# A change to a kernel

A Trainium2 kernel in raw Bass. Each change is traced through the code before it is run; then its result is given, and at the end why.

## The inputs

From the reference program:

~~~python
kernel_name = 'mk_conv_attn_hybrid_d2_conv_nchw512_r2_014330'
~~~

The reference program's inputs, by name, type and shape:

~~~text
x: float32 [8, 256, 32, 32]
L0_conv_gamma: float32 [1, 256, 1, 1]
L0_conv_w_qkv: float32 [768, 256]
L0_conv_w_out: float32 [256, 256]
L0_conv_cpb_w0: float32 [64, 2]
L0_conv_cpb_b0: float32 [64]
L0_conv_cpb_w1: float32 [64, 64]
L0_conv_cpb_b1: float32 [64]
L0_conv_cpb_w2: float32 [8, 64]
L0_conv_cpb_b2: float32 [8]
L1_attn_W: float32 [256, 768]
L1_attn_b: float32 [768]
L1_ffn_gate_weight: float32 [1, 256, 8]
L1_ffn_experts: float32 [8, 256, 256]
~~~

## The kernel

This version passes the check below. Parts that the changes do not touch are left out, as marked.

~~~python
import concourse.bass as bass
from concourse import mybir
from contextlib import ExitStack
def build(nc, x, gamma, wqkv, wout, w1q, b1cols, b1v, gatew, experts, relt, cw0, cb0, cw1, cb1, cw2, cb2,
          ident, rot, etab, out):
    F32, F16, U32 = mybir.dt.float32, mybir.dt.float16, mybir.dt.uint32
    ALU = mybir.AluOpType
    ACT = mybir.ActivationFunctionType
    AX = mybir.AxisListType
    B, C, N = x.shape
    P = 128
    KT = C // P
    NT = N // P
    H, D = 8, C // 8
# ... lines 15 to 20 left out
    E = gatew.shape[1]
    M = N // E
    WS = 64.0
    W1S = 16.0
    QS = float(D) ** -0.5
    CH = 512
    NC = N // CH
# ... lines 28 to 33 left out
    KTU = NT
# ... lines 35 to 37 left out
    edram = nc.dram_tensor("rel_embedding_halves", [2 * D, N], F16).ap()
    qk_dram = [nc.dram_tensor(f"query_key_halves_{i}", [B, G, (4, 6)[i], P, N], F16).ap() for i in range(2)]
    v_dram = [nc.dram_tensor(f"values_{i}", [B, P, NT, C], F32).ap() for i in range(2)]
    row_dram = [nc.dram_tensor(f"token_rows_{i}", [B // 2 * N, C + 1], F32).ap() for i in range(2)]
    o_dram = nc.dram_tensor("attended_halves", [B, P, 2, KT, N], F16).ap()
    x1_dram = nc.dram_tensor("tokens_after_first", [B, P, KT, N], F32).ap()
    t_dram = nc.dram_tensor("tokens_after_attention", [B, P, KT, N], F32).ap()
    ctx = ExitStack()
    with ctx:
        def sb(name, shape, dt):
            return ctx.enter_context(nc.sbuf_tensor(name, shape, dt))
        def sem(name):
            return ctx.enter_context(nc.semaphore(name))
# ... lines 51 to 54 left out
        gates = sb("gates", [P, B * NT * E], F32)
        idf = sb("idf", [P, P], F32)
# ... lines 57 to 63 left out
        PS = ctx.enter_context(nc.psum_tensor("PS", [P, 8, CH], F32))
# ... lines 65 to 73 left out
        with ExitStack() as es:
            def ssem(name):
                return es.enter_context(nc.semaphore(name))
            w_sum = KT * (3 * C + C + 4 * C)
            flat = es.enter_context(nc.sbuf_tensor("set_scratch", [P, 6 * N], F32))
# ... lines 79 to 83 left out
            mirrored = bass.AP(flat, SIDE * SIDE - 1, [[6 * N, H], [-1, SIDE * SIDE]])
            m_high = zf[0:H, 0:SIDE * SIDE].bitcast(F16)[:, 0:SIDE * SIDE]
            m_low = zf[0:H, 0:SIDE * SIDE].bitcast(F16)[:, SIDE * SIDE:2 * SIDE * SIDE]
            e_f = flat[0:D, 4 * N:5 * N]
            e_p = flat[0:D, 5 * N:6 * N].bitcast(F16).rearrange("p (s n) -> p s n", s=2)
# ... lines 89 to 113 left out
            def _(sp):
# ... lines 115 to 117 left out
                sp.dma_start(idf[:], ident).then_inc(cst_in, 16)
# ... lines 119 to 135 left out
                for n in range(BP):
                    sp.dma_start(bass.AP(wdram.tensor, n * HR * W, [[W, HR], [H * SIDE * W, W], [1, W]]),
                                 bass.AP(tdram.tensor, n * HR * SIDE + W - 1, [[SIDE, HR], [-1, W], [1, W]])
# ... lines 139 to 143 left out
            def centre_weights(pe, j):
# ... lines 145 to 152 left out
                for k_ in range(KT):
                    last = nc.tensor.matmul(PS[:, 4 + j % 4, 0:cols.stop - cols.start], cen[:, int(k_ != k), :], st[:, k_, cols],
# ... lines 155 to 157 left out
            def _(pe):
                pe.wait_ge(net_in, 7 * 16)
                for layer, (w_, src, rows) in enumerate(((c_w0, rel, 64), (c_w1, h0, 64), (c_w2, h1, H))):
                    for c in range(NR):
# ... lines 162 to 166 left out
                        nc.tensor.matmul(PS[0:rows, n % 4, 0:RC], w_, src[:, c * RC:(c + 1) * RC],
# ... lines 168 to 171 left out
            def _(act):
                for layer, (dst, b_, rows) in enumerate(((h0, c_b0, 64), (h1, c_b1, 64), (tab, c_b2, H))):
                    for c in range(NR):
                        n = layer * NR + c
                        act.wait_ge(net_mm, n + 1)
                        nc.scalar.activation(dst[:, c * RC:(c + 1) * RC], PS[0:rows, n % 4, 0:RC], ACT.Identity,
                                             bias=b_).then_inc(net_act, 1)
                        j = n - NR
                        if 0 <= j < len(WJ):
                            wd, _, k, cols, scale, _ = WJ[j]
                            act.wait_ge(w_mid, j + 1)
                            nc.scalar.activation(wd[:, 0, k, cols], PS[:, 4 + j % 4, 0:cols.stop - cols.start], ACT.Copy,
# ... lines 184 to 192 left out
                for odd in range(2):
                    for s in range(2):
                        rows = H // 2 * SIDE
                        act.dma_start(turned_bias[(2 * odd + s) * W:(2 * odd + s + 1) * W, :, :].rearrange("p h z -> p (h z)").rearrange(
                            "p (r w) -> p r w", w=W),
                            bass.AP(mdram.tensor, (2 * s + odd) * rows * SIDE, [[1, W], [SIDE, rows], [1, W]])
                            ).then_inc(mir_in, 16)
            @block.gpsimd
            def _(pool):
# ... lines 202 to 206 left out
                nc.gpsimd.tensor_tensor(cen[:, 0, :], idf[:], cen[:, 1, :], ALU.add).then_inc(centring, 1)
            @block.vector
            def _(dve):
                for layer, dst in enumerate((h0, h1)):
                    for c in range(NR):
# ... lines 212 to 214 left out
                        nc.vector.scalar_tensor_tensor(out=v, in0=v, scalar=0.1, in1=v, op0=ALU.mult,
                                                       op1=ALU.max).then_inc(net_dve, 1)
                        if n == NR - 1:
                            dve.wait_ge(g_in, 16)
                            dve.wait_ge(w_in, 16 * len(WL))
                            for k in range(KT):
                                nc.vector.tensor_scalar(WL[0][2][:, k, :], WL[0][2][:, k, :], gam[:, k:k + 1], None,
                                                        ALU.mult).then_inc(g_scaled, 1)
                        j = n - NR
                        if 0 <= j < len(WJ):
                            wd, _, k, cols, scale, _ = WJ[j]
                            dve.wait_ge(w_high, j + 1)
                            nc.vector.scalar_tensor_tensor(
                                out=wd[:, 1, k, cols], in0=PS[:, 4 + j % 4, 0:cols.stop - cols.start], scalar=scale,
                                in1=wd[:, 0, k, cols], op0=ALU.mult, op1=ALU.subtract).then_inc(w_low, 1)
                dve.wait_ge(mir_high, 1)
                nc.vector.tensor_tensor(m_low, mirrored, m_high, ALU.subtract).then_inc(mir_low, 1)
                dve.wait_ge(w_high, len(WJ) + 1)
                nc.vector.scalar_tensor_tensor(out=wout_p[:, 1], in0=WL[1][2], scalar=WS, in1=wout_p[:, 0], op0=ALU.mult,
                                               op1=ALU.subtract)
                dve.wait_ge(e_high, 1)
                nc.vector.scalar_tensor_tensor(out=e_p[:, 1, :], in0=e_f, scalar=W1S, in1=e_p[:, 0, :], op0=ALU.mult,
                                               op1=ALU.subtract).then_inc(e_low, 1)
                dve.wait_ge(cst_in, 48)
                with nc.allow_low_precision(reason="each sum has a single one among zeros"):
                    nc.vector.reduce_sum(eyes[:], bass.AP(idf, W - 1, [[P, P], [-1, W], [W, ROWS]]), AX.X)
                nc.vector.tensor_scalar(bcol[:, 0:4], bcol[:, 0:4], -QS * W1S, None, ALU.mult)
                nc.vector.tensor_scalar(bcol[:, 4:6], bcol[:, 4:6], W1S, None, ALU.mult)
# ... lines 243 to 245 left out
        def batch(dram, b):
            return dram[bass.ds(b, 1)]
        TT = CH // P
        NCH = B * NC
        def token_phase(kind):
            with ExitStack() as es:
                def ssem(name):
                    return es.enter_context(nc.semaphore(f"{name}_{kind}"))
                def tile(name, shape, dt):
                    return es.enter_context(nc.sbuf_tensor(f"{name}_{kind}", shape, dt))
# ... lines 256 to 261 left out
                XR, OR = 4, 3
# ... lines 263 to 272 left out
                if kind == 1:
                    oin = tile("oin", [P, OR, 2, KT, CH], F16)
                    rots = tile("rots", [P, 2, N], F32)
                    tf = tile("tf", [P, 2, 2, CH], F32)
                    rf = tile("rf", [P, 2, CH], F32)
                sems = [ssem(n) for n in ("full", "res", "bn", "agg", "std", "rstd_ok", "scaled", "high", "low", "q_high",
                                          "q_low", "turned", "added", "r_high", "r_low", "vals", "rot_in", "bias_in")]
                (full, res, bn, agg, std, rstd_ok, scaled, high, low, q_high, q_low, turned, added, r_high, r_low, vals,
# ... lines 281 to 303 left out
                def read_out(name):
# ... lines 305 to 311 left out
                    return {"proj": (res, KT * u + m + 1), "tp": (bn, TT * u + 2 * (m + 1)), "bc": (scaled, u + 1),
                            "v": (vals, NV * u + m + 1)}[what]
                def bank(name):
                    return PS[:, at[name] % 8, :]
# ... lines 316 to 319 left out
                with nc.Block() as block:
                    @block.sync
                    def _(sp):
# ... lines 323 to 334 left out
                        def store(u):
# ... lines 336 to 343 left out
                            sp.wait_ge(vals, NV * (u + 1))
                            sp.dma_start(v_dram[kind][b, :, (u % NC) * TT:(u % NC + 1) * TT], vst[:, u % 2]
                                         ).then_inc(v_stored[u % 2], 16)
                        ahead = OR if kind == 1 else XR
                        for u in range(ahead):
# ... lines 349 to 351 left out
                        for u in range(-2, NCH):
# ... lines 353 to 361 left out
                            if u + 2 + ahead - 1 >= ahead and u + 1 + ahead < NCH:
                                load(u + 1 + ahead)
# ... lines 364 to 372 left out
                    def _(pe):
# ... lines 374 to 389 left out
                        for name in order:
# ... lines 391 to 398 left out
                            elif what == "tp":
# ... lines 400 to 403 left out
                                for t in range(2):
                                    for k in range(KT):
                                        tok = slice((2 * m + t) * P, (2 * m + t + 1) * P)
                                        last = nc.tensor.transpose(ps[:, t * C + k * P:t * C + (k + 1) * P],
                                                                   xin[:, u % XR, k, tok], idf[:])
                            elif what == "bc":
                                pe.wait_ge(rstd_ok, u + 1)
                                for t in range(TT):
                                    last = nc.tensor.matmul(ps[:, t * P:(t + 1) * P], rs[:, u % 2, t:t + 1].broadcast_to([P, P]),
                                                            idf[:], start=True, stop=True)
# ... lines 414 to 425 left out
                    def _(act):
# ... lines 427 to 439 left out
                        for name in order:
# ... lines 441 to 458 left out
                            elif what == "v" and kind == 0:
# ... lines 460 to 462 left out
                                nc.scalar.activation(vst[:, u % 2, 2 * m:2 * m + 2, :].rearrange("p t c -> p (t c)"),
                                                     bank(name), ACT.Copy, scale=1.0 / SC).then_inc(vals, 1)
# ... lines 465 to 469 left out
                    def _(pool):
                        def split(c):
                            pool.wait_ge(high, c + 1)
                            nc.gpsimd.tensor_tensor(xl[:, c % 3], xn[:, c % 2], xh[:, c % 3], ALU.subtract).then_inc(low, 1)
                        def add(s):
# ... lines 475 to 477 left out
                            nc.gpsimd.tensor_tensor(rf[:, s % 2, :], tf[:, s % 2, 0, :], tf[:, s % 2, 1, :],
                                                    ALU.add).then_inc(added, 1)
                        def turned_low(u, g):
                            s = u * G + g
                            pool.wait_ge(r_high, s + 1)
                            nc.gpsimd.tensor_tensor(stg[:, u % 2, g, 3, :], rf[:, s % 2, :], stg[:, u % 2, g, 2, :],
                                                    ALU.subtract).then_inc(r_low, 1)
                        for name in order:
# ... lines 486 to 488 left out
                            if kind == 1 and what == "qk":
                                g, w = divmod(m, NQ // G)
                                if w == 1:
                                    add(u * G + g)
# ... lines 493 to 497 left out
                    def _(dve):
# ... lines 499 to 505 left out
                        for name in order:
# ... lines 507 to 510 left out
                            if what == "proj":
                                dve.wait_ge(full, n + 1)
                                dve.wait_ge(loaded[u % XR], 16 * (u // XR + 1))
                                nc.vector.scalar_tensor_tensor(out=xin[:, u % XR, m, :], in0=bank(name), scalar=1.0 / WS,
                                                               in1=xin[:, u % XR, m, :], op0=ALU.mult,
                                                               op1=ALU.add).then_inc(res, 1)
# ... lines 517 to 525 left out
                            elif what == "bc":
# ... lines 527 to 532 left out
                                nc.vector.tensor_tensor(xn[:, u % 2], xin[:, u % XR], bank(name).unsqueeze(1).broadcast_to(
                                    [P, KT, CH]), ALU.mult).then_inc(scaled, 1)
                            elif what == "qk":
# ... lines 536 to 538 left out
                                if kind == 0:
                                    dve.wait_ge(q_high, 2 * s + w + 1)
                                    nc.vector.scalar_tensor_tensor(out=lo, in0=bank(name), scalar=(QS, 1.0)[w] / SC, in1=hi,
                                                                   op0=ALU.mult, op1=ALU.subtract).then_inc(q_low, 1)
                                    continue
                                b_ = bcol[:, w * G + g:w * G + g + 1]
                                if w < 2:
# ... lines 546 to 549 left out
                                    if w == 1:
                                        nc.vector.scalar_tensor_tensor(out=tf[:, s % 2, 1, :], in0=bank(name), scalar=b_,
                                                                       in1=rots[:, 1, tok], op0=ALU.add,
                                                                       op1=ALU.mult).then_inc(turned, 1)
                                if w != 1:
                                    dve.wait_ge(q_high, 2 * s + w // 2 + 1)
                                    nc.vector.scalar_tensor_tensor(out=lo, in0=bank(name), scalar=b_, in1=hi, op0=ALU.add,
                                                                   op1=ALU.subtract).then_inc(q_low, 1)
                                if w == 0:
                                    nc.vector.scalar_tensor_tensor(out=tf[:, s % 2, 0, :], in0=bank(name), scalar=b_,
                                                                   in1=rots[:, 0, tok], op0=ALU.add,
                                                                   op1=ALU.mult).then_inc(turned, 1)
                            elif kind == 1:
# ... lines 563 to 565 left out
                                nc.vector.scalar_tensor_tensor(
                                    out=vst[:, u % 2, 2 * m:2 * m + 2, :], in0=bank(name).rearrange("p (t c) -> p t c", t=2),
                                    scalar=1.0 / SC, in1=bvb[:].unsqueeze(1).broadcast_to([P, 2, C]), op0=ALU.mult,
                                    op1=ALU.add).then_inc(vals, 1)
                reset(sems)
        def attention_first():
            with ExitStack() as es:
                def ssem(name):
                    return es.enter_context(nc.semaphore(f"{name}_af"))
                def tile(name, shape, dt):
                    return es.enter_context(nc.sbuf_tensor(f"{name}_af", shape, dt))
                LEAD = 3 * D
                KS = tile("KS", [P, 2, HG, N], F16)
                QS_ = tile("QS", [P, 2, HG, N], F16)
                KM = tile("KM", [P, 2, N], F16)
                QM = tile("QM", [P, 2, 2, N], F16)
                V = tile("V", [P, 2, NT, C // G], F32)
# ... lines 583 to 591 left out
                max_ps = [PS[:, 2 * i:2 * i + 2, :].rearrange("p a n -> p (a n)") for i in range(2)]
                score_ps = [PS[:, 4 + i, :] for i in range(3)]
                out_ps = PS[:, 7, :]
# ... lines 595 to 609 left out
                def load_group(sp, q, b, g):
                    src = batch(qk_dram[0], b)[:, g].rearrange("a s p n -> (a p) s n")
                    for s, plane in ((0, 2), (1, 0)):
                        into = KM[:, q % 2, 0:CH] if s == 0 else QM[:, q % 2, 0, :]
                        sp.dma_start(into, src[:, plane, 0:CH] if s == 0 else src[:, plane, :]).then_inc(stk[q % 2], 16)
                        for h in range(2):
                            rows, back = slice(h * P // 2, (h + 1) * P // 2), slice((1 - h) * P // 2, (2 - h) * P // 2)
                            into = KM[rows, q % 2, CH:N] if s == 0 else QM[rows, q % 2, 1, :]
                            sp.dma_start(into, src[back, plane, CH:N] if s == 0 else src[back, plane, :]).then_inc(stk[q % 2], 16)
# ... lines 619 to 634 left out
                def max_products(pe, n, u, ms):
                    g, first = queries(u)
                    if ms[0] == MH:
                        pe.wait_ge(max_read, n)
                        nc.tensor.transpose(max_ps[n % 2][0:HG * TT, 0:P], row_min[:], idf[:]).then_inc(max_full, 1)
# ... lines 640 to 651 left out
                def max_reduce(dve, n, u, m):
                    g, first = queries(u)
                    dve.wait_ge(max_full, n + 1)
                    if m < MH:
                        t, j = divmod(m, HG)
                        z = (ZU - W - ROWS * (first // P + t)) * W
                        nc.vector.tensor_tensor_reduce(
                            out=max_ps[n % 2], in0=max_ps[n % 2], in1=bias[:, g * HG + j, z:z + N], scale=-1.0, scalar=3.0e38,
                            op0=ALU.add, op1=ALU.min, accum_out=row_min[:, j * TT + t:j * TT + t + 1]).then_inc(max_read, 1)
# ... lines 661 to 716 left out
                with nc.Fori(0, B // NB) as i_:
                    with nc.Block() as block:
                        @block.sync
                        def _(sp):
# ... lines 721 to 726 left out
                            for u in range(NU):
                                q = u // NC
                                if u % NC == 0:
                                    if q >= 1:
                                        sp.wait_ge(full, u * SU)
                                    load_group(sp, q + 1, (b0 + (q + 1) // G) % B, (q + 1) % G)
                                    if q >= 1:
                                        sp.wait_ge(weighed, u * KTU)
                                    load_values(sp, q + 1, (b0 + (q + 1) // G) % B, (q + 1) % G)
# ... lines 736 to 834 left out
                        def _(pool):
                            def finish(u):
                                pool.wait_ge(taken, u + 1)
                                pool.wait_ge(max_read, job_at[(u, "den")] + 1)
                                nc.gpsimd.tensor_tensor(oS[:, u % 2], oS[:, u % 2], rec[:, u % 2, :], ALU.mult).then_inc(scaled, 1)
# ... lines 840 to 844 left out
                                nc.gpsimd.tensor_tensor(oH[:, 1, :], oS[:, u % 2], oH[:, 0, :],
                                                        ALU.subtract).then_inc(fin, 1)
                            def add_tile(n):
# ... lines 848 to 856 left out
                                nc.gpsimd.tensor_tensor(acc[:, u % 2], so_far, prob[:, n % PR], ALU.add).then_inc(acc_ok, 1)
# ... lines 858 to 877 left out
        def attention_keys_first():
            with ExitStack() as es:
                def ssem(name):
                    return es.enter_context(nc.semaphore(f"{name}_kf"))
                def tile(name, shape, dt):
                    return es.enter_context(nc.sbuf_tensor(f"{name}_kf", shape, dt))
                QHH, KHL, QL, KH1 = range(4)
                LEAD = 2 * D
                stacks = tile("stacks", [P, 2, 4, HG, N], F16)
                V = tile("V", [P, 2, NT, C], F32)
                res_ = tile("res", [P, 2, KT, N], F32)
# ... lines 889 to 898 left out
                max_ps = [PS[:, 2 * i:2 * i + 2, :].rearrange("p a n -> p (a n)") for i in range(2)]
                score_ps = [PS[:, 4 + i, :] for i in range(2)]
                out_ps = PS[:, 6, :]
                den_ps = PS[:, 7, :]
# ... lines 903 to 937 left out
                def max_product(pe, n, u, m):
                    slot, first = queries(u)
                    if m == MH:
                        pe.wait_ge(max_read, n)
                        nc.tensor.transpose(max_ps[n % 2][0:HG * TT, 0:P], row_min[:], idf[:]).then_inc(max_full, 1)
# ... lines 943 to 952 left out
                def max_reduce(dve, n, u, m):
# ... lines 954 to 956 left out
                    else:
                        nc.vector.tensor_scalar(max_row[:, u % 2, :], max_ps[n % 2][0:HG * TT, 0:P], -1.0 / (W1S * W1S), None,
                                                ALU.mult).then_inc(max_read, 1)
# ... lines 960 to 970 left out
                with nc.Block() as block:
                    @block.sync
                    def _(sp):
# ... lines 974 to 980 left out
                        for q in range(2):
                            sp.dma_start(stacks[D:2 * D, q, KH1], edram[0:D, :].unsqueeze(1).broadcast_to([D, HG, N])
# ... lines 983 to 1010 left out
                with nc.Fori(0, B // NB) as i_:
                    with nc.Block() as block:
                        @block.sync
                        def _(sp):
                            b0 = i_ * NB
                            load_residual(sp, 0, b0)
                            for u in range(NU):
                                q, bb = u // NC, u // UB
                                if u % NC == 0:
                                    if q >= 1:
                                        sp.wait_ge(full, u * SU)
                                    load_group(sp, q + 1, (b0 + (q + 1) // G) % B, (q + 1) % G)
                                if u % UB == 0:
                                    if bb >= 1:
                                        sp.wait_ge(weighed, u * KTU)
                                    load_values(sp, bb + 1, (b0 + bb + 1) % B)
# ... lines 1027 to 1121 left out
                        def _(pool):
                            def finish(u):
# ... lines 1124 to 1127 left out
                                nc.gpsimd.tensor_tensor(oN[:], oS[:, u % 2, :], rec[:, u % 2, :], ALU.mult).then_inc(scaled, 1)
# ... lines 1129 to 1131 left out
                                nc.gpsimd.tensor_tensor(r, r, oN[:], ALU.add).then_inc(fin, 1)
                            def add_tile(n):
# ... lines 1134 to 1142 left out
                                nc.gpsimd.tensor_tensor(acc[:, u % 2], so_far, prob[:, n % PR], ALU.add).then_inc(acc_ok, 1)
# ... lines 1144 to 1152 left out
                                if u >= 2:
                                    dve.wait_ge(scaled, u - 1)
                                c = slice(piece * CH // PIECES, (piece + 1) * CH // PIECES)
                                nc.vector.reciprocal(rec[:, u % 2, c], den_ps[:, c]).then_inc(recd, 1)
                            for n in range(NU * KTU + REC + PIECES):
                                if n < NU * KTU:
                                    for u, m in step_jobs[n]:
                                        max_reduce(dve, job_at[(u, m)], u, m)
                                u, piece = n // KTU - 1, n % KTU - REC
                                if u >= 0 and 0 <= piece < PIECES:
                                    reciprocal(u, piece)
                    reset(sems)
        token_phase(0)
        attention_first()
        turned.close()
        token_phase(1)
        attention_keys_first()
        def tail():
            BE, HB_, RW, CHK = B * E, B // 2, C + 1, B * NC
            NF = BE // 2
            NE_ = KT * E * C // CH
            GR, RR, FR, OR = 8, 8, 4, 3
            with ExitStack() as es:
                def ssem(name):
                    return es.enter_context(nc.semaphore(f"{name}_t"))
                def tile(name, shape, dt):
                    return es.enter_context(nc.sbuf_tensor(f"{name}_t", shape, dt))
                EC = E * C
                ex_f = zf[:, 0:KT * EC].rearrange("p (k n) -> p k n", k=KT)
                ex_p = zf[:, KT * EC:2 * KT * EC].bitcast(F16).rearrange("p (s k n) -> p s k n", s=2, k=KT)
                xin = zf[:, 10240:10240 + XR_ * KT * CH].rearrange("p (r k n) -> p r k n", r=XR_, k=KT)
                rows = tile("rows", [P, 3, TT, RW], F32)
                xh = tile("xh", [P, 3, KT, CH], F16)
                xl = tile("xl", [P, 3, KT, CH], F16)
                st6 = tile("st6", [P, 2, TT, 6], F32)
                mv = tile("mv", [P, 2, TT, 2], F32)
                sd = tile("sd", [P, 2, TT], F32)
                lg = tile("lg", [P, 2, TT, E], F32)
                gate_f = tile("gate_f", [P, KT, E], F32)
                one = tile("one", [P, P], F32)
# ... lines 1193 to 1203 stand in the diff
                cf = tile("cf", [P, BE], F32)
                G_ = tile("G", [P, BE, RW], F32)
                R_ = tile("R", [P, RR, RW], F32)
                gh = tile("gh", [P, 3, C], F16)
                gl = tile("gl", [P, 3, C], F16)
                FT_ = tile("FT", [P, FR, TT, RW], F32)
                osb = zf[:, 10240:10240 + OR * KT * CH].rearrange("p (r k n) -> p r k n", r=OR, k=KT)
                (gate_in, ex_in, centring, g_mid, g_high, g_low, turned, copied, bn, agg, std, rstd_ok, high, low, logit,
                 scaled, gated, e_mid, e_high, e_low, prt, tot, ch, g_t, m_t, tk, k_t, fills,
                 idx_ok, tr, gh_ok, gl_ok, cf_ok, mm, r_ok, f_tr, f_act, f_dve) = (ssem(n) for n in (
                     "gate_in", "ex_in", "centring", "g_mid", "g_high", "g_low", "turned", "copied", "bn", "agg", "std",
                     "rstd_ok", "high", "low", "logit", "scaled", "gated", "e_mid", "e_high", "e_low", "prt", "tot", "ch", "g_t", "m_t", "tk", "k_t", "fills", "idx_ok", "tr", "gh_ok",
                     "gl_ok", "cf_ok", "mm", "r_ok", "f_tr", "f_act", "f_dve"))
                loaded = [ssem(f"loaded{i}") for i in range(XR_)]
                row_st = [ssem(f"row_st{i}") for i in range(3)]
                fetched = [ssem(f"fetched{i}") for i in range(GR)]
                put = [ssem(f"put{i}") for i in range(RR)]
                f_in = [ssem(f"f_in{i}") for i in range(FR)]
                f_out = [ssem(f"f_out{i}") for i in range(OR)]
                g4 = gates[:].rearrange("p (b t e) -> p b t e", b=B, t=NT)
                tp = [PS[:, 2 * i:2 * i + 2, :].rearrange("p a n -> p (a n)") for i in range(2)]
                g_ps = [PS[:, 4 + i, :] for i in range(2)]
                def fetch_of(n):
                    return fetched[n % GR], 16 * (n // GR + 1)
                def put_of(n):
                    return put[n % RR], 16 * (n // RR + 1)
                def who(n):
                    h, r = divmod(n, NF)
                    e, bl = divmod(r, HB_)
                    return h, e, (h * HB_ + bl) * E + e
                def half_rows(u):
                    b, h = divmod(u, NC)
                    r0 = (b % HB_) * N + h * CH
                    return row_dram[b // HB_][r0:r0 + CH, :].rearrange("(t p) c -> p t c", p=P)
                def final_at(n):
                    if n == BE + 1:
                        return range((BE - NF - 5) // 4 + 1, CHK)
                    if n >= NF + 5 and (n - NF - 5) % 4 == 0:
                        return [(n - NF - 5) // 4]
                    return []
                with nc.Block() as block:
# ... lines 1245 to 1276 left out
                    def _(pe):
                        pe.wait_ge(gate_in, 16)
                        pe.wait_ge(centring, 2)
                        for m in range(KT):
                            for k in range(KT):
                                last = nc.tensor.matmul(PS[:, 7, m * E:(m + 1) * E], cen[:, int(k != m), :], gate_f[:, k, :],
                                                        start=(k == 0), stop=(k == KT - 1))
                        last.then_inc(g_mid, 1)
                        def centre(j):
                            m, q = j % KT, j // KT
                            if j == 0:
                                pe.wait_ge(ex_in, 16 * KT)
                            if j == 1:
                                pe.wait_ge(g_low, 1)
                            if j >= 2:
                                pe.wait_ge(e_low, j - 1)
                            for k in range(KT):
                                last = nc.tensor.matmul(PS[:, 6 + j % 2, :], cen[:, int(k != m), :],
                                                        ex_f[:, k, q * CH:(q + 1) * CH], start=(k == 0), stop=(k == KT - 1))
                            last.then_inc(e_mid, 1)
                        for s in range(CHK + 2):
                            if s < CHK:
                                pe.wait_ge(loaded[s % XR_], 16 * (s // XR_ + 1))
                                if s >= 2:
                                    pe.wait_ge(copied, s - 1)
                                for t in range(TT):
                                    for k in range(KT):
                                        last = nc.tensor.transpose(tp[s % 2][:, t * C + k * P:t * C + (k + 1) * P],
                                                                   xin[:, s % XR_, k, t * P:(t + 1) * P], idf[:])
                                last.then_inc(turned, 1)
                            u = s - 2
                            if u >= 0:
                                if u == 0:
                                    pe.wait_ge(g_low, 1)
                                pe.wait_ge(low, KT * (u + 1))
                                if u >= 2:
                                    pe.wait_ge(scaled, u - 1)
                                for t in range(TT):
                                    n = 0
                                    for k in range(KT):
                                        for src, w in ((xh, 0), (xh, 1), (xl, 0)):
                                            last = nc.tensor.matmul(g_ps[u % 2][:, t * E:(t + 1) * E],
                                                                    src[:, u % 3, k, t * P:(t + 1) * P], gate_p[:, w, k, :],
                                                                    start=(n == 0), stop=(n == 3 * KT - 1))
                                            n += 1
                                last.then_inc(logit, 1)
                            if s >= 2 and s % 2 == 1 and s // 2 - 1 < NE_:
                                centre(s // 2 - 1)
# ... lines 1325 to 1337 stand in the diff
                                pe.wait_ge(*fetch_of(n))
                                if n >= 2:
                                    pe.wait_ge(gl_ok, n - 1)
                                for k in range(KT):
                                    last = nc.tensor.transpose(PS[:, 2 + n % 2, k * P:(k + 1) * P],
                                                               G_[:, n, k * P:(k + 1) * P], idf[:])
                                last.then_inc(tr, 1)
                            m = n - 1
                            if 0 <= m < BE:
                                e = who(m)[1]
                                if m == 0:
                                    pe.wait_ge(e_low, NE_)
                                pe.wait_ge(gl_ok, m + 1)
                                if m >= 2:
                                    pe.wait_ge(r_ok, m - 1)
                                i = 0
                                for k in range(KT):
                                    for src, w in ((gh, 0), (gh, 1), (gl, 0)):
                                        last = nc.tensor.matmul(PS[:, 4 + m % 2, 0:C], src[:, m % 3, k * P:(k + 1) * P],
                                                                ex_p[:, w, k, e * C:(e + 1) * C], start=(i == 0),
                                                                stop=(i == 3 * KT - 1))
                                        i += 1
                                last.then_inc(mm, 1)
                            for u in final_at(n):
                                pe.wait_ge(f_in[u % FR], 16 * (u // FR + 1))
                                if u >= 2:
                                    pe.wait_ge(f_act, u - 1)
                                    pe.wait_ge(f_dve, u - 1)
                                for k in range(KT):
                                    for t in range(TT):
                                        last = nc.tensor.transpose(PS[:, 6 * (u % 2) + k, t * P:(t + 1) * P],
                                                                   FT_[:, u % FR, t, k * P:(k + 1) * P], idf[:])
                                last.then_inc(f_tr, 1)
                    @block.scalar
                    def _(act):
                        act.wait_ge(g_mid, 1)
                        nc.scalar.activation(gate_p[:, 0], PS[:, 7, 0:KT * E].rearrange("p (k e) -> p k e", k=KT), ACT.Copy,
                                             scale=WS).then_inc(g_high, 1)
                        for s in range(CHK + 2):
                            if s < CHK:
# ... lines 1378 to 1392 left out
                            if s >= 2 and s % 2 == 1 and s // 2 - 1 < NE_:
                                j = s // 2 - 1
                                act.wait_ge(e_mid, j + 1)
                                nc.scalar.activation(ex_p[:, 0, j % KT, j // KT * CH:(j // KT + 1) * CH], PS[:, 6 + j % 2, :],
# ... lines 1397 to 1403 left out
                        for n in range(BE + 2):
                            if n < BE:
# ... lines 1406 to 1408 left out
                                nc.scalar.copy(gh[:, n % 3, :], PS[:, 2 + n % 2, 0:C]).then_inc(gh_ok, 1)
                            for u in final_at(n):
# ... lines 1411 to 1413 left out
                                nc.scalar.copy(osb[:, u % OR, 0, :], PS[:, 6 * (u % 2), :]).then_inc(f_act, 1)
# ... lines 1415 to 1418 left out
                    def _(pool):
                        nc.gpsimd.tensor_tensor(cen[:, 0, :], idf[:], ones[:], ALU.subtract).then_inc(centring, 1)
                        nc.gpsimd.memset(cen[:, 1, :], -1.0 / C).then_inc(centring, 1)
                        nc.gpsimd.memset(one[:], 1.0).then_inc(fills, 1)
                        for b in range(B):
                            nc.gpsimd.memset(boff[:, b * E:(b + 1) * E], float((b % HB_) * N)).then_inc(fills, 1)
                        nc.gpsimd.memset(R_[:], 0.0).then_inc(fills, 1)
                        for u in range(CHK):
# ... lines 1427 to 1429 left out
                            for k in range(KT):
                                nc.gpsimd.tensor_tensor(xl[:, u % 3, k], xin[:, u % XR_, k], xh[:, u % 3, k],
                                                        ALU.subtract).then_inc(low, 1)
                        def fetch(n):
# ... lines 1434 to 1436 left out
                            nc.gpsimd.indirect_dma_start(
                                out=G_[:, n, :], out_offset=None, in_=row_dram[h],
                                in_offset=bass.IndirectOffsetOnAxis(ap=idxT[:, c:c + 1], axis=0),
                                bounds_check=HB_ * N - 1).then_inc(fetched[n % GR], 16)
                        def scatter(n):
# ... lines 1442 to 1445 left out
                            nc.gpsimd.indirect_dma_start(
                                out=row_dram[h], out_offset=bass.IndirectOffsetOnAxis(ap=idxT[:, c:c + 1], axis=0),
                                in_=R_[:, n % RR, :], in_offset=None,
                                bounds_check=HB_ * N - 1).then_inc(put[n % RR], 16)
                        pool.wait_ge(rows_out, 1)
                        pool.wait_ge(idx_ok, 1)
                        for n in range(NF):
                            fetch(n)
                        for n in range(BE):
# ... lines 1455 to 1458 left out
                            if n + NF < BE:
                                fetch(n + NF)
                    @block.vector
                    def _(dve):
                        dve.wait_ge(g_high, 1)
                        nc.vector.scalar_tensor_tensor(out=gate_p[:, 1], in0=PS[:, 7, 0:KT * E].rearrange("p (k e) -> p k e", k=KT),
                                                       scalar=WS, in1=gate_p[:, 0], op0=ALU.mult,
                                                       op1=ALU.subtract).then_inc(g_low, 1)
                        for s in range(CHK + 3):
# ... lines 1468 to 1474 left out
                                    dve.wait_ge(bn, TT * s + t + 1)
                                    nc.vector.bn_aggr(mv[:, s % 2, t, :], st6[:, s % 2, t, :]).then_inc(agg, 1)
                            u = s - 1
                            if 0 <= u < CHK:
                                dve.wait_ge(std, u + 1)
                                nc.vector.reciprocal(rows[:, u % 3, :, C], sd[:, u % 2, :]).then_inc(rstd_ok, 1)
                            u = s - 2
                            if 0 <= u < CHK:
                                dve.wait_ge(logit, u + 1)
                                dve.wait_ge(rstd_ok, u + 1)
                                nc.vector.tensor_tensor(lg[:, u % 2], g_ps[u % 2][:, 0:TT * E].rearrange("p (t e) -> p t e", t=TT),
                                                        rows[:, u % 3, :, C:C + 1].broadcast_to([P, TT, E]),
                                                        ALU.mult).then_inc(scaled, 1)
                                dve.wait_ge(scaled, u + 1)
                                nc.vector.tensor_scalar(gates[:, u * TT * E:(u + 1) * TT * E],
                                                        lg[:, u % 2].rearrange("p t e -> p (t e)"), 1.0 / WS, GATE_EPS,
                                                        ALU.mult, ALU.max).then_inc(gated, 1)
                            if s >= 2 and s % 2 == 1 and s // 2 - 1 < NE_:
                                j = s // 2 - 1
                                cols = slice(j // KT * CH, (j // KT + 1) * CH)
                                dve.wait_ge(e_high, j + 1)
                                nc.vector.scalar_tensor_tensor(out=ex_p[:, 1, j % KT, cols], in0=PS[:, 6 + j % 2, :], scalar=WS,
                                                               in1=ex_p[:, 0, j % KT, cols], op0=ALU.mult,
                                                               op1=ALU.subtract).then_inc(e_low, 1)
                        dve.wait_ge(gated, CHK)
                        chain = [0]
                        def link(ins):
                            chain[0] += 1
                            ins.then_inc(ch, 1)
                            dve.wait_ge(ch, chain[0])
                        p3 = part[:].rearrange("p (b e) -> p b e", b=B)
                        r3 = rcp[:].rearrange("p (b e) -> p b e", b=B)
                        rt = rcp[:].rearrange("p (b t) -> p b t", b=B)
                        pt3 = part[:].rearrange("p (b t) -> p b t", b=B)
                        for n in range(SINKHORN):
                            nc.vector.reduce_sum(p3, g4.rearrange("p b t e -> p b e t"), AX.X).then_inc(prt, 1)
                            dve.wait_ge(tot, n + 1)
                            link(nc.vector.reciprocal(rcp[:], PS[:, 2, 0:BE]))
                            link(nc.vector.tensor_tensor(g4, g4, r3.unsqueeze(2).broadcast_to([P, B, NT, E]), ALU.mult))
# ... lines 1514 to 1534 stand in the diff
                                c = who(n)[2]
                                dve.wait_ge(gh_ok, n + 1)
                                if n >= 3:
                                    dve.wait_ge(mm, n - 2)
                                nc.vector.tensor_tensor(gl[:, n % 3, :], PS[:, 2 + n % 2, 0:C], gh[:, n % 3, :],
                                                        ALU.subtract).then_inc(gl_ok, 1)
                                dve.wait_ge(*fetch_of(n))
                                nc.vector.tensor_scalar(cf[:, n:n + 1], G_[:, n, C:C + 1], valT[:, c:c + 1], 1.0 / WS,
                                                        ALU.mult, ALU.mult).then_inc(cf_ok, 1)
                            m = n - 1
                            if 0 <= m < BE:
                                dve.wait_ge(mm, m + 1)
                                dve.wait_ge(cf_ok, m + 1)
                                if m >= RR:
                                    dve.wait_ge(*put_of(m - RR))
                                nc.vector.scalar_tensor_tensor(out=R_[:, m % RR, 0:C], in0=PS[:, 4 + m % 2, 0:C],
                                                               scalar=cf[:, m:m + 1], in1=G_[:, m, 0:C], op0=ALU.mult,
                                                               op1=ALU.add).then_inc(r_ok, 1)
                            for u in final_at(n):
                                dve.wait_ge(f_tr, u + 1)
                                if u >= OR:
                                    dve.wait_ge(f_out[u % OR], 16 * (u // OR))
                                nc.vector.tensor_copy(osb[:, u % OR, 1, :], PS[:, 6 * (u % 2) + 1, :]).then_inc(f_dve, 1)
        rows_out = sem("rows_out")
        XR_ = 4
        tail()
def kernel(**inputs):
    import numpy as np
    import concourse.bacc as _bacc
    from concourse import mybir as _mybir
    from concourse.bass_utils import run_bass_kernel_spmd as _run
    a = {k: np.asarray(v) for k, v in inputs.items()}
    B, C, HH, WW = a["x"].shape
    N, H = HH * WW, 8
    D = C // H
    con = np.ascontiguousarray
    wqkv = con(a["L0_conv_w_qkv"].T)
    wout = con(a["L0_conv_w_out"].T)
    w1 = a["L1_attn_W"].reshape(C, H, 3, D)
# ... lines 1574 to 1584 left out
    ang = div[:, None] * np.arange(N)[None, :]
# ... lines 1586 to 1589 left out
    data = {
        "x": con(a["x"].reshape(B, C, N)),
# ... lines 1592 to 1603 left out
    out = nc.dram_tensor("out_0", [B, C, N], _mybir.dt.float32, kind="ExternalOutput").ap()
    build(nc, **args, out=out)
    res = _run(nc, [{f"in_{k}": v for k, v in data.items()}], core_ids=[0])
    return res.results[0]["out_0"].reshape(B, C, HH, WW)
~~~

## The check

Each version is built for the chip and then run in the instruction-level simulator with its race detector on. The run must end, and the outputs must be finite and agree with the reference within bounds. A version can fail by a data race, a semaphore race, a deadlock, NaN or inf, wrong values, a read of memory that it has not written, or a refusal by the build. The simulator fills memory that was never written with NaN and refuses most reads of bytes that still belong to an earlier tile. The race detector takes semaphore waits and drains, with what follows from them, as order. Queue order serves between TensorE's matmuls and transposes, except in the row-tile case below; on another engine it does not order a compute instruction's write after an earlier compute instruction's read, whatever the distance. It also counts as data races, when nothing orders them, two engines on one PSUM bank and 32-partition quadrant, reads included; two matmuls from different row tiles of one tiling mode into one bank and quadrant; and two Pool instructions in which different Q7 cores both read or both write the same 16 partitions, the cores being counted from each operand's start partition. A wait on an engine's compute instruction covers its earlier compute instructions. Most reads of SBUF or PSUM bytes last written under another tensor's name are refused, padding included.

## Change 1, to the kernel above

~~~diff
--- before.py
+++ after.py
@@ -1193,11 +1193,14 @@
                 cen = tile("cen", [P, 2, P], F32)
                 part = tile("part", [P, BE], F32)
                 rcp = tile("rcp", [P, BE], F32)
-                gsrc = tile("gsrc", [P, NT, BE], F32)
-                gW = tile("gW", [BE, N], F32)
-                vals = tile("vals", [BE, M], F32)
-                idx = tile("idx", [BE, M], U32)
-                idxf = tile("idxf", [BE, M], F32)
+                gsrc = tile("gsrc", [P, TT, 2 * BE], F32)
+                gW = tile("gW", [2 * BE, CH], F32)
+                vals = tile("vals", [2 * BE, M], F32)
+                idx = tile("idx", [2 * BE, M], U32)
+                idxf = tile("idxf", [2 * BE, M], F32)
+                facing = tile("facing", [2 * BE, M], F32)
+                ahead = tile("ahead", [P, BE], F32)
+                apart = tile("apart", [P, BE], F32)
                 boff = tile("boff", [P, BE], F32)
                 idxT = tile("idxT", [P, BE], U32)
                 valT = tile("valT", [P, BE], F32)
@@ -1325,13 +1328,13 @@
                         for n in range(SINKHORN):
                             pe.wait_ge(prt, n + 1)
                             nc.tensor.matmul(PS[:, 2, 0:BE], one[:], part[:], start=True, stop=True).then_inc(tot, 1)
-                        pe.wait_ge(g_t, 1)
-                        for t in range(NT):
-                            last = nc.tensor.transpose(PS[0:BE, t // 4, (t % 4) * P:(t % 4 + 1) * P], gsrc[:, t, :], idf[:])
+                        pe.wait_ge(g_t, 2)
+                        for t in range(TT):
+                            last = nc.tensor.transpose(PS[:, 0, t * P:(t + 1) * P], gsrc[:, t, :], idf[:])
                         last.then_inc(m_t, 1)
-                        pe.wait_ge(tk, 2)
-                        nc.tensor.transpose(PS[:, 3, 0:BE], idxf[:], idf[0:BE, 0:BE])
-                        nc.tensor.transpose(PS[:, 3, BE:2 * BE], vals[:], idf[0:BE, 0:BE]).then_inc(k_t, 1)
+                        pe.wait_ge(tk, 4)
+                        nc.tensor.transpose(PS[:, 3, 0:2 * BE], idxf[:], idf[:])
+                        nc.tensor.transpose(PS[:, 3, 2 * BE:4 * BE], facing[:], idf[:]).then_inc(k_t, 1)
                         pe.wait_ge(idx_ok, 2)
                         for n in range(BE + 2):
                             if n < BE:
@@ -1514,21 +1517,34 @@
                             link(nc.vector.reduce_sum(pt3, g4, AX.X))
                             link(nc.vector.reciprocal(rt, pt3))
                             link(nc.vector.tensor_tensor(g4, g4, rt.unsqueeze(3).broadcast_to([P, B, NT, E]), ALU.mult))
-                        nc.vector.tensor_copy(gsrc[:].rearrange("p t (b e) -> p t b e", b=B),
-                                              g4.rearrange("p b t e -> p t b e")).then_inc(g_t, 1)
+                        for h in range(2):
+                            nc.vector.tensor_copy(gsrc[:, :, h * BE:(h + 1) * BE].rearrange("p t (b e) -> p t b e", b=B),
+                                                  g4[:, :, h * TT:(h + 1) * TT].rearrange("p b t e -> p t b e")).then_inc(g_t, 1)
                         dve.wait_ge(m_t, 1)
-                        link(nc.vector.tensor_copy(gW[:].rearrange("p (a n) -> p a n", a=2), PS[0:BE, 0:2, :]))
+                        link(nc.vector.tensor_copy(gW[:], PS[:, 0, :]))
                         for r in range(M // 8):
                             top = vals[:, 8 * r:8 * r + 8]
                             link(nc.vector.max(top, gW[:]))
                             link(nc.vector.max_index(idx[:, 8 * r:8 * r + 8], top, gW[:]))
                             if r + 1 < M // 8:
                                 link(nc.vector.match_replace(gW[:], top, gW[:], -1.0))
-                        nc.vector.tensor_copy(idxf[:], idx[:]).then_inc(tk, 2)
+                        def backwards(t_):
+                            return bass.AP(t_, BE * M + M - 1, [[M, BE], [-1, M]])
+                        nc.vector.tensor_copy(idxf[0:BE, :], idx[0:BE, :]).then_inc(tk, 1)
+                        nc.vector.tensor_scalar(idxf[BE:2 * BE, :], backwards(idx), float(CH), None, ALU.add).then_inc(tk, 1)
+                        nc.vector.tensor_copy(facing[0:BE, :], vals[0:BE, :]).then_inc(tk, 1)
+                        nc.vector.tensor_copy(facing[BE:2 * BE, :], backwards(vals)).then_inc(tk, 1)
                         dve.wait_ge(k_t, 1)
                         dve.wait_ge(fills, B + 2)
-                        nc.vector.tensor_tensor(idxT[:], PS[:, 3, 0:BE], boff[:], ALU.add).then_inc(idx_ok, 1)
-                        nc.vector.tensor_copy(valT[:], PS[:, 3, BE:2 * BE]).then_inc(idx_ok, 1)
+                        i_a, i_b, v_a, v_b = (PS[:, 3, n * BE:(n + 1) * BE] for n in range(4))
+                        link(nc.vector.tensor_copy(cf[:], v_b))
+                        link(nc.vector.tensor_tensor(ahead[:], v_a, cf[:], ALU.is_ge))
+                        link(nc.vector.tensor_copy(rcp[:], i_b))
+                        link(nc.vector.tensor_tensor(apart[:], i_a, rcp[:], ALU.subtract))
+                        link(nc.vector.tensor_tensor(boff[:], rcp[:], boff[:], ALU.add))
+                        link(nc.vector.tensor_tensor(apart[:], apart[:], ahead[:], ALU.mult))
+                        nc.vector.tensor_tensor(idxT[:], apart[:], boff[:], ALU.add).then_inc(idx_ok, 1)
+                        nc.vector.tensor_tensor(valT[:], v_a, cf[:], ALU.max).then_inc(idx_ok, 1)
                         dve.wait_ge(idx_ok, 2)
                         for n in range(BE + 2):
                             if n < BE:
~~~

### Trace

1. Hunks in order.
- Tiles: `gsrc` becomes [P, TT, 2\*BE], `gW` [2\*BE, CH]; `vals`, `idx`, `idxf` get 2\*BE rows; `facing`, `ahead`, `apart` are new.
- PE: waits `g_t` 2, makes TT transposes into bank 0 on all partitions, waits `tk` 4, makes two transposes into bank 3 columns 0:2\*BE and 2\*BE:4\*BE, increments `k_t`.
- DVE: two copies to `gsrc`; `gW` from bank 0; the rounds run over 512 columns; four staging instructions (`tk` 1 each); then a merge through `cf`, `rcp`, `ahead`, `apart`, `boff` to `idxT` and `valT`.

2. Sizes. `tp` gives two banks, 1024 columns, to TT\*C with TT = CH/P = 4, so C = 256 and KT = 2. The old copy to `gW` viewed [BE, N] as 2 banks, so N = 1024 and NT = 8. The old transpose of `idxf` [BE, M] filled `PS[:, 3, 0:BE]`, so M = 128 and E = N/M = 8. The new transpose of `gsrc[:, t, :]` writes `PS[:, 0, ...]`, all 128 partitions, so 2\*BE = 128, BE = 64, B = 8. With those values `idf[:]` as identity fits every new transpose: 128 input partitions, 128 by 128.

3. Space. `gsrc` is 4\*128\*4 = 2048 bytes, as was 8\*64\*4. `gW` falls from 4096 to 2048. `facing` adds 512, `ahead` and `apart` 256 each. The net is 1024 bytes less per partition, so no overflow is introduced.

4. `gsrc` filling. For h = 0 the copy reads `g4[:, :, 0:4]` and writes columns 0:64; for h = 1 it reads 4:8 and writes 64:128. Together they write every byte that PE reads. Both operands are partition plus t, b, e: three free dims. `g4` was finished by a `link`, which waits on `ch`. Each copy adds 1 to `g_t`, both on DVE, and PE waits for 2. Covered.

5. Bank 0. Column t\*P+p of row h\*64+be is token h\*512 + t\*128 + p, so row 64+be holds the second half. Could an earlier reader of bank 0 still be running? Bank 0 was `tp[0]`, read by chunk copies. DVE waits `gated` CHK, which follows its own statistics, and `std` CHK. The ACT lines that increment `copied` are among the left-out ones; the old transposes wrote banks 0 and 1 behind the same `g_t` edge. The new partitions 64:128 belong to the same full-height chunk instructions as 0:64, so an order that covers those instructions covers all quadrants. `std` CHK also comes from ACT, and a wait on an engine's compute instruction covers its earlier compute instructions, provided the last copy precedes it. That proviso rests on hidden lines and is not altered here.

6. Selection. `gW[:]` [128, 512] is copied from `PS[:, 0, :]` after `m_t`. Sixteen rounds of 8 give 128 of 512 in descending order; `max`, `max_index` and `match_replace` are each linked. At r = 15, `vals[:, 120:128]` and `idx[:, 120:128]` are written and no replacement follows. All 128 columns have a writer.

7. Is `backwards` a legal operand and does it reach the right bytes? `bass.AP(t_, BE * M + M - 1, [[M, BE], [-1, M]])` starts at element 64\*128 + 127: partition 64, column 127. Dim 0 steps 128, one row of the tensor, over 64 partitions; the later dim steps -1 and ends at column 0. The Trainium skill's SBUF page requires dim 0 to step exactly one row and later dims to remain in the partition; both hold. `mirrored` builds a negative-step operand for VectorE in the same form. Output slices `[BE:2 * BE]` also start at partition 64.

8. Dtype in `tensor_scalar(idxf[BE:2 * BE, :], backwards(idx), float(CH), None, ALU.add)`: a U32 input with an fp32 immediate and F32 output. The VectorE page says that compute is FP32 with integer inputs converted, exact below 2^24; values are 512 to 1023. Legal and exact.

9. Staging order. The four instructions read `idx` and `vals` after linked writers and write disjoint halves of `idxf` and `facing`. Increments reach `tk` 4, all by DVE; PE waits 4. No shortfall, and no second engine raises it.

10. Bank 3 columns: 0:64 index a, 64:128 index b reversed and raised by 512, 128:192 value a, 192:256 value b reversed. `i_a, i_b, v_a, v_b` as n\*64 slices match. DVE waits `k_t`, on the second transpose, which covers the first. No other engine touches bank 3 in between: PE next waits `idx_ok` 2.

11. Does pairing choose the top 128? For two descending lists, max(a[i], b[127-i]) is exactly the set of the largest 128 of both. Rows i change order, but index and value move together, and gather, weight and scatter go row by row. Equality prefers a, the lower token, through `is_ge`. The set is right.

12. Arithmetic. `apart` = i_a - i_b; `boff` = i_b + b offset; `apart` times 0 or 1; the sum is i_a + offset or i_b + offset. Largest is 3\*1024 + 1023, exact, never negative. `valT` is the max, consistent with `ahead`.

13. PSUM inputs. `ahead` has `v_a` with `cf`, `apart` has `i_a` with `rcp`, `valT` has `v_a` with `cf`: one PSUM input each. The PSUM page warns that a second is read as zeros; the copies to `cf` and `rcp` avoid that.

14. Borrowed tiles. `rcp` was last read as `rt` in a linked multiply, so its rewrite is ordered. `boff` is written by Pool memsets; `fills` counts one + 8 + one = B + 2 and DVE waits that before updating it. In-place updates of `boff` and `apart` use identical operands.

15. Could `cf[:, n:n+1]` in the final loop overwrite a pending read? `valT` is the last whole read of `cf`; it raises `idx_ok` to 2, and `dve.wait_ge(idx_ok, 2)` stands before the loop. Closed. The first `cf` copy is linked, so the write-after-write is ordered too.

16. Pool waits `idx_ok` 1 for `idxT`. DVE increments it first on `idxT`, then on `valT`, so value 1 means `idxT`. PE's first write to bank 3, at n = 1, comes after `idx_ok` 2, which covers the bank-3 read in `valT`.

17. Weighing. No fault was found. The riskiest new access is the reversed read of partitions 64:128, closed by its offset `BE * M + M - 1` and step pair; next is the reuse of `cf`, closed by the `idx_ok` 2 wait. What remains open is hidden ACT order around bank 0 and builder checks. The forecast is that the version passes.

Verdict before the run: it passes the check (chance of passing: 86 in 100).

### Result

The version passed the check. It also gave the right result on a Trainium2 chip.

## Why change 1 passed

A near version failed with a data race:

~~~text
RaceCondition: Single-core race (core 0)
WRITE(idxT_t) without proper synchronization with prior op READ(idxT_t) that updates fetched0_t to 16, but this WRITE only waited on fetched0_t >= 0 since its last clear or decrement (48 increments before that are not counted).
Prior Instruction I-34561 :  PL DMACopy out=[dt.float32@G_t_set:[[16448, 128], [1, 257]]] in=[dt.float32@token_rows_0_set:[[257, 4096], [1, 257]], dt.uint32@idxT_t_set:[[64, 128], [1, 1]], R[Pool_val_4095_34559]] queue=qPoolDynamic mode=Copy oob_is_err=True cce_op=AluOpType.bypass single_packet=False ant_dge_precooked=False  update:S[fetched0_t]+=16
[cut]
~~~

From that version to this one:

~~~diff
--- before.py
+++ after.py
@@ -1539,5 +1539,4 @@
                         i_a, i_b, v_a, v_b = (PS[:, 3, n * BE:(n + 1) * BE] for n in range(4))
                         link(nc.vector.tensor_copy(cf[:], v_b))
-                        nc.vector.tensor_tensor(valT[:], v_a, cf[:], ALU.max).then_inc(idx_ok, 1)
                         link(nc.vector.tensor_tensor(ahead[:], v_a, cf[:], ALU.is_ge))
                         link(nc.vector.tensor_copy(rcp[:], i_b))
@@ -1546,4 +1545,5 @@
                         link(nc.vector.tensor_tensor(apart[:], apart[:], ahead[:], ALU.mult))
                         nc.vector.tensor_tensor(idxT[:], apart[:], boff[:], ALU.add).then_inc(idx_ok, 1)
+                        nc.vector.tensor_tensor(valT[:], v_a, cf[:], ALU.max).then_inc(idx_ok, 1)
                         dve.wait_ge(idx_ok, 2)
                         for n in range(BE + 2):
~~~

The place where the near version broke is the release of `idxT` to Pool. Pool passes `pool.wait_ge(idx_ok, 1)` and then runs `fetch(n)`, whose indirect DMA takes its row offsets from `idxT[:, c:c + 1]`. Two DVE instructions raise `idx_ok`. In this version the first raise hangs on the `idxT` add and the second on the `valT` max, so value 1 means the offsets are written.

The near version put the `valT` max, with its increment, straight after the copy to `cf`. Value 1 then came five linked instructions before `idxT`, and Pool could fetch with offsets not yet written. The message shows this: the prior read is the Pool DMACopy from `token_rows_0_set` through `idxT_t_set`, which raises `fetched0_t` to 16. The unsynchronised access is a write of `idxT_t`, whose issuer had waited only for `fetched0_t >= 0`. The message prints no id for the write; the only `idxT` write printed is the DVE add.

The rule comes from the code: a threshold of 1 stands for whichever increment is first. PE and DVE wait for 2, so either order serves them. No chip run of the near version is shown.

The trace in hindsight. The forecast was right. Step 16 decided it: "DVE increments it first on `idxT`, then on `valT`, so value 1 means `idxT`", which is exactly what the near version lost. The closing step put the reversed view and the reuse of `cf` first in risk and did not list the Pool wait, although step 16 had closed it. Step 5 rested on left-out ACT lines for the old readers of bank 0. The pass settles that doubt and the builder checks for the simulator, and the chip run gave the right result.

To carry over. When two instructions raise one semaphore and another engine waits for 1, check which raise comes first in the changed order and whether it belongs to the data that engine reads.
